# Cross-attention: re-spaced row-maximum matmuls, interleaved with the score matmuls on the tensor engine

A Trainium2 kernel in raw Bass, reviewed for correctness before it was run.

## The reference

~~~python
import numpy as np
import jax
import jax.numpy as jnp
def _softmax(x, axis=-1):
    return jax.nn.softmax(x, axis=axis)
def _gelu(x):
    return jax.nn.gelu(x, approximate=True)
def _silu(x):
    return jax.nn.silu(x)
def _sigmoid(x):
    return jax.nn.sigmoid(x)
def _layernorm(x, axis=-1, eps=1e-05):
    m = jnp.mean(x, axis=axis, keepdims=True)
    v = jnp.var(x, axis=axis, keepdims=True)
    return (x - m) / jnp.sqrt(v + eps)
def _scatter_add(tgt, idx, src, axis=0):
    return tgt.at[idx].add(src)
def _segment_sum(src, seg, n):
    return jax.ops.segment_sum(src, seg, n)
kernel_name = 'mk_decoder_postln_d1_seqx_r4_a0d5a2'
def setup_inputs(seed: int=0):
    np.random.seed(seed)
    _w = jnp.asarray
    def _rec_inputs():
        import jax
        import jax.numpy as jnp
        _rk = jax.random.key(seed)
        x = 7.22e-05 + 1 * jax.random.normal(jax.random.fold_in(_rk, 1), (4, 512, 512), jnp.float32)
        _lenS = 512 - jax.random.randint(jax.random.fold_in(_rk, 7), (4,), 0, max(1, 512 // 4) + 1, jnp.int32)
        _lenS2 = 1024 - jax.random.randint(jax.random.fold_in(_rk, 8), (4,), 0, max(1, 1024 // 4) + 1, jnp.int32)
        _ctx_2048P = jax.random.normal(jax.random.fold_in(_rk, 11), (4, 16, 512), jnp.float32)
        _ctx_2048c = jax.random.dirichlet(jax.random.fold_in(_rk, 511), 0.3 * jnp.ones((16,), jnp.float32), (4, 1024))
        _ctx_2048t = jnp.einsum('bsk,bkd->bsd', _ctx_2048c, _ctx_2048P)
        _ctx_2048t = _ctx_2048t * jax.lax.rsqrt(jnp.mean(jnp.square(_ctx_2048t)) + 1e-12) * 0.953939
        ctx_2048 = 4.13588e-05 + 0.999923 * (_ctx_2048t + 0.3 * jax.random.normal(jax.random.fold_in(_rk, 611), (4, 1024, 512), jnp.float32))
        _validS = jnp.arange(512)[None, :] < _lenS[:, None]
        _validS2 = jnp.arange(1024)[None, :] < _lenS2[:, None]
        _causal = jnp.tril(jnp.ones((512, 512), dtype=bool))
        mask_BxS2_bf1 = jnp.ones((4, 1024), dtype=bool)
        return (x, ctx_2048, mask_BxS2_bf1)
    x, ctx_2048, mask_BxS2_bf1 = _rec_inputs()
    def _L0_attn_setup():
        import jax, jax.numpy as jnp
        import numpy as np
        H = 16
        key = jax.random.key(seed)
        ks = jax.random.split(key, 9)
        L, N, E, I = (512, 2, 512, 512)
        s = 0.02
        return {'query': jax.random.normal(ks[0], (L, N, E), jnp.float32), 'q_proj': jax.random.normal(ks[1], (I, E), jnp.float32) * s, 'q_bias': jax.random.normal(ks[2], (I,), jnp.float32) * s, 'k_proj': jax.random.normal(ks[3], (I, E), jnp.float32) * s, 'k_bias': jax.random.normal(ks[4], (I,), jnp.float32) * s, 'v_proj': jax.random.normal(ks[5], (I, E), jnp.float32) * s, 'v_bias': jax.random.normal(ks[6], (I,), jnp.float32) * s, 'out_proj': jax.random.normal(ks[7], (E, I), jnp.float32) * s, 'out_bias': jax.random.normal(ks[8], (E,), jnp.float32) * s}
    _L0_attn_all = _L0_attn_setup()
    _L0_attn_in = {k: v for k, v in _L0_attn_all.items() if k in ('q_proj', 'q_bias', 'k_proj', 'k_bias', 'v_proj', 'v_bias', 'out_proj', 'out_bias')}
    del _L0_attn_all
    def _L0_xattn_setup():
        import jax, jax.numpy as jnp
        import numpy as np
        import math
        D_MODEL = 512
        N_Q_HEADS = 16
        N_KV_HEADS = 4
        HEAD_DIM = D_MODEL // N_Q_HEADS
        B = 4
        S = 256
        def _alibi_slopes(num_heads):
            n = 2 ** int(math.floor(math.log2(num_heads)))
            m0 = 2.0 ** (-8.0 / n)
            return m0 ** jnp.arange(1, n + 1, dtype=jnp.float32)
        key = jax.random.key(seed)
        ks = jax.random.split(key, 8)
        xavier = lambda k, fi, fo: jax.random.normal(k, (fi, fo), jnp.float32) * math.sqrt(2.0 / (fi + fo))
        return {'query': jax.random.normal(ks[0], (B, S, D_MODEL), jnp.float32), 'key': jax.random.normal(ks[1], (B, S, D_MODEL), jnp.float32), 'value': jax.random.normal(ks[2], (B, S, D_MODEL), jnp.float32), 'mask': jnp.ones((B, S), dtype=bool), 'Wq': xavier(ks[3], D_MODEL, N_Q_HEADS * HEAD_DIM), 'Wk': xavier(ks[4], D_MODEL, N_KV_HEADS * HEAD_DIM), 'Wv': xavier(ks[5], D_MODEL, N_KV_HEADS * HEAD_DIM), 'Wo': xavier(ks[6], D_MODEL, D_MODEL)}
    _L0_xattn_all = _L0_xattn_setup()
    _L0_xattn_in = {k: v for k, v in _L0_xattn_all.items() if k in ('Wq', 'Wk', 'Wv', 'Wo')}
    del _L0_xattn_all
    def _L0_ffn_setup():
        import jax, jax.numpy as jnp
        import numpy as np
        ACT_BITS = 8
        EPS = 1e-05
        def act_quant(x, bits=ACT_BITS):
            qb = float(2 ** (bits - 1))
            scale = qb / jnp.clip(jnp.max(jnp.abs(x), axis=-1, keepdims=True), EPS)
            xq = jnp.clip(jnp.round(x * scale), -qb, qb - 1) / scale
            return x + jax.lax.stop_gradient(xq - x)
        def weight_quant(w):
            scale = 1.0 / jnp.clip(jnp.mean(jnp.abs(w)), EPS)
            wq = jnp.clip(jnp.round(w * scale), -1.0, 1.0) / scale
            return w + jax.lax.stop_gradient(wq - w)
        def fwht(x):
            shape = x.shape
            n = shape[-1]
            x = x.reshape(-1, n)
            h = 1
            while h < n:
                x = x.reshape(-1, n // (2 * h), 2, h)
                a, b = (x[..., 0, :], x[..., 1, :])
                x = jnp.stack([a + b, a - b], axis=-2).reshape(-1, n)
                h *= 2
            return (x * (1.0 / np.sqrt(n)).astype(np.float32)).reshape(shape)
        def bitlinear(x, w):
            return jnp.einsum('bsh,oh->bso', act_quant(x), weight_quant(w))
        def h_bitlinear(x, w):
            return jnp.einsum('bsh,oh->bso', act_quant(fwht(x)), weight_quant(w))
        key = jax.random.key(seed)
        k1, k2, k3, k4 = jax.random.split(key, 4)
        H, I = (512, 2048)
        B, S = (4, 512)
        std_in = 1.0 / np.sqrt(H)
        std_mid = 1.0 / np.sqrt(I)
        return {'x': jax.random.normal(k1, (B, S, H), dtype=jnp.float32), 'w_gate': jax.random.normal(k2, (I, H), dtype=jnp.float32) * std_in, 'w_up': jax.random.normal(k3, (I, H), dtype=jnp.float32) * std_in, 'w_down': jax.random.normal(k4, (H, I), dtype=jnp.float32) * std_mid}
    _L0_ffn_all = _L0_ffn_setup()
    _L0_ffn_in = {k: v for k, v in _L0_ffn_all.items() if k in ('w_gate', 'w_up', 'w_down')}
    del _L0_ffn_all
    return {'x': x, 'ctx_2048': ctx_2048, 'mask_BxS2_bf1': mask_BxS2_bf1, 'L0_attn_q_proj': _L0_attn_in['q_proj'], 'L0_attn_q_bias': _L0_attn_in['q_bias'], 'L0_attn_k_proj': _L0_attn_in['k_proj'], 'L0_attn_k_bias': _L0_attn_in['k_bias'], 'L0_attn_v_proj': _L0_attn_in['v_proj'], 'L0_attn_v_bias': _L0_attn_in['v_bias'], 'L0_attn_out_proj': _L0_attn_in['out_proj'], 'L0_attn_out_bias': _L0_attn_in['out_bias'], 'L0_xattn_Wq': _L0_xattn_in['Wq'], 'L0_xattn_Wk': _L0_xattn_in['Wk'], 'L0_xattn_Wv': _L0_xattn_in['Wv'], 'L0_xattn_Wo': _L0_xattn_in['Wo'], 'L0_ffn_w_gate': _L0_ffn_in['w_gate'], 'L0_ffn_w_up': _L0_ffn_in['w_up'], 'L0_ffn_w_down': _L0_ffn_in['w_down']}
def reference(x, ctx_2048, mask_BxS2_bf1, L0_attn_q_proj, L0_attn_q_bias, L0_attn_k_proj, L0_attn_k_bias, L0_attn_v_proj, L0_attn_v_bias, L0_attn_out_proj, L0_attn_out_bias, L0_xattn_Wq, L0_xattn_Wk, L0_xattn_Wv, L0_xattn_Wo, L0_ffn_w_gate, L0_ffn_w_up, L0_ffn_w_down):
    import jax
    import jax.numpy as jnp
    def _L0_attn_ref(query, q_proj, q_bias, k_proj, k_bias, v_proj, v_bias, out_proj, out_bias):
        import jax, jax.numpy as jnp
        import numpy as np
        H = 16
        L, N, E = query.shape
        h = H
        d = q_proj.shape[0] // h
        scale = d ** (-0.5)
        def split_heads(x):
            return x.reshape(L, N, h, d).transpose(1, 2, 0, 3)
        q = split_heads(query @ q_proj.T + q_bias) * scale
        k = split_heads(query @ k_proj.T + k_bias)
        v = split_heads(query @ v_proj.T + v_bias)
        scores = jnp.einsum('nhld,nhkd->nhlk', q, k)
        causal = jnp.tril(jnp.ones((L, L), dtype=bool))
        scores = jnp.where(causal, scores, jnp.float32(-10000.0))
        attn = jax.nn.softmax(scores, axis=-1)
        ctx = jnp.einsum('nhlk,nhkd->nhld', attn, v)
        ctx = ctx.transpose(2, 0, 1, 3).reshape(L, N, h * d)
        return ctx @ out_proj.T + out_bias
    def _L0_xattn_ref(query, key, value, mask, Wq, Wk, Wv, Wo):
        import jax, jax.numpy as jnp
        import numpy as np
        import math
        D_MODEL = 512
        N_Q_HEADS = 16
        N_KV_HEADS = 4
        HEAD_DIM = D_MODEL // N_Q_HEADS
        B = 4
        S = 256
        def _alibi_slopes(num_heads):
            n = 2 ** int(math.floor(math.log2(num_heads)))
            m0 = 2.0 ** (-8.0 / n)
            return m0 ** jnp.arange(1, n + 1, dtype=jnp.float32)
        b, q_len, d = query.shape
        kv_len = key.shape[1]
        G = N_KV_HEADS
        Hpg = N_Q_HEADS // G
        dh = HEAD_DIM
        Q = (query @ Wq).reshape(b, q_len, G, Hpg, dh)
        K = (key @ Wk).reshape(b, kv_len, G, dh)
        V = (value @ Wv).reshape(b, kv_len, G, dh)
        Q = Q / math.sqrt(dh)
        scores = jnp.einsum('bqghd,bkgd->bghqk', Q, K)
        rel = jnp.arange(kv_len, dtype=jnp.float32)[None, :] - jnp.arange(q_len, dtype=jnp.float32)[:, None]
        m = _alibi_slopes(N_Q_HEADS).reshape(1, G, Hpg, 1, 1)
        scores = scores + m * rel[None, None, None]
        neg = jnp.finfo(scores.dtype).min
        scores = jnp.where(mask[:, None, None, None, :], scores, neg)
        w = jax.nn.softmax(scores, axis=-1)
        out = jnp.einsum('bghqk,bkgd->bqghd', w, V)
        out = out.reshape(b, q_len, G * Hpg * dh)
        return out @ Wo
    def _L0_ffn_ref(x, w_gate, w_up, w_down):
        import jax, jax.numpy as jnp
        import numpy as np
        ACT_BITS = 8
        EPS = 1e-05
        def act_quant(x, bits=ACT_BITS):
            qb = float(2 ** (bits - 1))
            scale = qb / jnp.clip(jnp.max(jnp.abs(x), axis=-1, keepdims=True), EPS)
            xq = jnp.clip(jnp.round(x * scale), -qb, qb - 1) / scale
            return x + jax.lax.stop_gradient(xq - x)
        def weight_quant(w):
            scale = 1.0 / jnp.clip(jnp.mean(jnp.abs(w)), EPS)
            wq = jnp.clip(jnp.round(w * scale), -1.0, 1.0) / scale
            return w + jax.lax.stop_gradient(wq - w)
        def fwht(x):
            shape = x.shape
            n = shape[-1]
            x = x.reshape(-1, n)
            h = 1
            while h < n:
                x = x.reshape(-1, n // (2 * h), 2, h)
                a, b = (x[..., 0, :], x[..., 1, :])
                x = jnp.stack([a + b, a - b], axis=-2).reshape(-1, n)
                h *= 2
            return (x * (1.0 / np.sqrt(n)).astype(np.float32)).reshape(shape)
        def bitlinear(x, w):
            return jnp.einsum('bsh,oh->bso', act_quant(x), weight_quant(w))
        def h_bitlinear(x, w):
            return jnp.einsum('bsh,oh->bso', act_quant(fwht(x)), weight_quant(w))
        gate = bitlinear(x, w_gate)
        up = bitlinear(x, w_up)
        intermediate = jax.nn.silu(gate) * up
        return h_bitlinear(intermediate, w_down)
    x = _layernorm(x + _L0_attn_ref(x, L0_attn_q_proj, L0_attn_q_bias, L0_attn_k_proj, L0_attn_k_bias, L0_attn_v_proj, L0_attn_v_bias, L0_attn_out_proj, L0_attn_out_bias), axis=-1)
    x = _layernorm(x + _L0_xattn_ref(x, ctx_2048, ctx_2048, mask_BxS2_bf1, L0_xattn_Wq, L0_xattn_Wk, L0_xattn_Wv, L0_xattn_Wo), axis=-1)
    x = _layernorm(x + _L0_ffn_ref(x, L0_ffn_w_gate, L0_ffn_w_up, L0_ffn_w_down), axis=-1)
    return x
_drawn_inputs = setup_inputs
def setup_inputs(seed=0):
    import zlib
    import numpy as np
    out = dict(_drawn_inputs(seed))
    spreads = {}
    factors = {'L0_attn_q_proj': 3.892,
     'L0_attn_q_bias': 39.293,
     'L0_attn_k_proj': 3.911,
     'L0_attn_k_bias': 64.0,
     'L0_attn_v_bias': 6.883,
     'L0_attn_out_bias': 3.52}
    for name, (base, spread) in spreads.items():
        noise = np.random.default_rng([zlib.crc32(name.encode()), seed]).standard_normal(out[name].shape)
        drawn = base * np.exp(spread * noise) if base else spread * noise
        out[name] = jnp.asarray(drawn.astype(out[name].dtype))
    for name, factor in factors.items():
        out[name] = (out[name] * factor).astype(out[name].dtype)
    return out
~~~

## The kernel before

This version passed the check below.

Parts that the change does not touch are left out, as marked.

~~~python
import numpy as np
import concourse.bass as bass
from concourse import mybir
from contextlib import ExitStack
F32 = mybir.dt.float32
BF16 = mybir.dt.bfloat16
U8 = mybir.dt.uint8
ACT = mybir.ActivationFunctionType
ALU = mybir.AluOpType
AX = mybir.AxisListType
P = 128
B, S, D = 4, 512, 512
S2 = 1024
H, DH = 16, 32
G = 4
HPG = H // G
I = 2048
KT = D // P
NT = S // P
KVT = S2 // P
MI = I // P
EPS = 1e-5
SCALE = DH ** -0.5
MAGIC = 1.5 * 2.0 ** 23
MASKED = -2.0 ** 100
def self_attention(nc, A, x_sb):
    with ExitStack() as ctx:
        def sb(name, shape, dt=F32):
            return ctx.enter_context(nc.sbuf_tensor("a_" + name, shape, dt))
        def sem(name):
            return ctx.enter_context(nc.semaphore("a_" + name))
# ... lines 32 to 57 left out
        ps_qkv = [ctx.enter_context(nc.psum_tensor(f"a_ps_qkv{n}", [P, D], F32)) for n in range(4)]
        ps_t = ctx.enter_context(nc.psum_tensor("a_ps_t", [P, D], F32))
        ps_o = [ctx.enter_context(nc.psum_tensor(f"a_ps_o{n}", [P, D], F32)) for n in range(2)]
# ... lines 61 to 77 left out
        ROWS = 11
        STEPS_ATT = 4 + 3 * (3 + 9)
        STEPS_LN = B * 4 + 1 + B
        NRING = len(ps_qkv)
# ... lines 82 to 137 left out
        def _(pe):
            def project(i, b, first=False):
                for w in range(3):
                    n = 3 * b + w
                    if not first or n >= NRING:
                        pe.wait_ge(qkv_taken, 3 * B * i + n - NRING + 1)
                    for k in range(KT):
                        last = nc.tensor.matmul(slot(i, n), xT[:, k, b, :], w_qkv[:, k, w * D:(w + 1) * D],
                                                start=k == 0, stop=k == KT - 1)
                    last.then_inc(qkv_done, 1)
            def slot(i, n):
                return ps_qkv[n % 4][:]
            def transpose(i):
                for b in range(B):
# ... lines 152 to 189 left out
        def _(dve):
# ... lines 191 to 196 left out
            def count(ins, other):
                ins.then_inc(other, 1)
            def row(i, b, first=False):
                for w in range(3):
                    n = 3 * b + w
# ... lines 202 to 205 left out
                q, k, v = (qkv[:, w] for w in range(3))
                if not first:
                    dve.wait_ge(t_done, B * i)
                if b == 0:
                    nc.vector.tensor_copy(cx[:, 0, :], v[:, 0, :]).then_inc(ctx_ready, 1)
                    return
                n = b + 1
                pr = prod[:, 0:n, :]
# ... lines 214 to 232 left out
                dve.wait_ge(ctx_ready, B * i + b + 1)
            def norm(i):
                dve.wait_ge(xn_in, 16 * i + 16)
                for b in range(B):
# ... lines 237 to 239 left out
                    link(nc.vector.tensor_tensor(y[:, b, :], y[:, b, :], b_out[:], ALU.add))
                    link(nc.vector.bn_stats(stats[:, b, :], y[:, b, :]))
                link(nc.vector.tensor_tensor(mean[:], stats[:, :, 1], stats[:, :, 4], ALU.add))
                link(nc.vector.tensor_tensor(dif[:], stats[:, :, 1], stats[:, :, 4], ALU.subtract))
                link(nc.vector.tensor_tensor(sq[:], dif[:], dif[:], ALU.mult))
                link(nc.vector.tensor_tensor(var[:], stats[:, :, 2], stats[:, :, 5], ALU.add))
                nc.vector.scalar_tensor_tensor(out=var[:], in0=sq[:], scalar=D / 4.0, in1=var[:], op0=ALU.mult,
                                               op1=ALU.add).then_inc(var_ready, 1)
                link(nc.vector.tensor_scalar(mean[:], mean[:], 0.5, None, ALU.mult))
                dve.wait_ge(std_done, i + 1)
                link(nc.vector.reciprocal(rstd[:], std[:]))
                for b in range(B):
                    link(nc.vector.tensor_scalar(
                        x_sb[:, bass.ds(B * i + b, 1), :].rearrange("p o c -> p (o c)"), y[:, b, :],
                        mean[:, b:b + 1], rstd[:, b:b + 1], ALU.subtract, ALU.mult))
            dve.wait_ge(consts_in, 48)
            for b in range(B):
                row(0, b, True)
            start[0] += done[0]
            done[0] = 0
            def tile(i):
                row(i, 0)
                row(i, 1)
                norm(i - 1)
                row(i, 2)
                row(i, 3)
            tile(1)
            per = done[0]
            start0 = start[0] + per
            with dve.Fori(2, NT) as i:
                start[0] = start0 + (i - 2) * per
                done[0] = 0
                tile(i)
            start[0] = start0 + (NT - 2) * per
            done[0] = 0
            norm(NT - 1)
MASK_ROW = 9
def cross_schedule(turn):
    slots = {n: [] for n in range(BLOCKS + 1)}
    if turn != "first":
        slots[1].append(("den", G - 1, "before"))
        for t in range(NT):
            slots[4 + t].append(("out", t, "before"))
        slots[STD_SLOT + 2].append(("norm", 0, "before"))
    for m in range(MX):
        slots[5 + m * 23 // MX].append(("mx", 1, m))
        if turn != "last":
            slots[BLOCKS // 2 + 4 + m * 23 // MX].append(("mx", 0, m))
    slots[29].append(("ext", 1, 0))
    for u in range(G - 1):
        slots[(u + 1) * BPU + 1].append(("den", u, "now"))
    if turn != "last":
        for kind, n, at in (("T", 0, 11), ("T", 1, 12), ("T", 2, 13), ("T", 3, 14), ("Q", 0, 15), ("Q", 1, 16), ("Q", 2, 18),
                            ("Q", 3, 19), ("K", 0, 21), ("K", 1, 23), ("V", 0, 25), ("V", 1, 27)):
            slots[at].append((kind, n, 0))
        slots[60].append(("ext", 0, 0))
    else:
        slots[BLOCKS].append(("den", G - 1, "end"))
        slots[BLOCKS] += [("out", t, "end") for t in range(NT)] + [("norm", 0, "end")]
    return slots
def job_numbers(slots):
    names = [j for n in sorted(slots) for j in slots[n] if j[0] not in ("mx", "norm")]
    return {j: n for n, j in enumerate(names)}
HALF_HEADS = H // 2
BPU = 2 * KVT
BLOCKS = G * BPU
MX = HALF_HEADS * NT * 2
STD_SLOT = 8
RING = 4
FIRST = [("T", t, 0) for t in range(NT)] + [("Q", g, 0) for g in range(G)] + [("K", c, 0) for c in range(2)] \
    + [("V", c, 0) for c in range(2)]
def cross_attention(nc, A, x_sb):
    with ExitStack() as ctx:
        def sb(name, shape, dt=F32):
            return ctx.enter_context(nc.sbuf_tensor("c_" + name, shape, dt))
        def sem(name):
            return ctx.enter_context(nc.semaphore("c_" + name))
        wq = sb("wq", [P, KT, D])
        wk = sb("wk", [P, KT, P])
        wv = sb("wv", [P, KT, P])
        wo = sb("wo", [P, KT, D])
        ident = sb("ident", [P, P])
        ident_b = sb("ident_b", [P, P], BF16)
        ones = sb("ones", [P, DH])
        eps = sb("eps", [P, 1])
        mask = sb("mask", [B, S2], U8)
        mask_b = sb("mask_b", [B, S2], BF16)
        mask_rows = nc.dram_tensor("mask_rows", [B, S2], BF16, kind="Internal").ap()
        ctxT = sb("ctxT", [P, KT, S2])
        xcur = sb("xcur", [P, NT, D])
        xT = sb("xT", [P, KT, S])
        y = xT
        full = sb("full", [P, 2, S])
        q_hi = sb("q_hi", [P, G, S], BF16)
        q_mid = sb("q_mid", [P, G, S], BF16)
        q_lo = sb("q_lo", [P, G, S], BF16)
        k_hi = sb("k_hi", [P, S2], BF16)
        k_mid = sb("k_mid", [P, S2], BF16)
        k_lo = sb("k_lo", [P, S2], BF16)
        v_next = sb("v_next", [P, KVT, P])
        v = sb("v", [P, KVT, P])
        q1 = sb("q1", [P, 2, HALF_HEADS, S], BF16)
        q2 = sb("q2", [P, 2, HALF_HEADS, S], BF16)
        k1 = sb("k1", [P, 2, 2, S2], BF16)
        k2 = sb("k2", [P, 2, 2, S2], BF16)
        probs = sb("probs", [P, RING, 2 * S])
        acc = sb("acc", [P, HPG, S])
        cT = sb("cT", [P, G, S])
        rden = sb("rden", [P, S])
        mx_parts = sb("mx_parts", [P, NT * HALF_HEADS, 2])
        mx = sb("mx", [P, NT * HALF_HEADS])
        mx_rest = sb("mx_rest", [P, NT * HALF_HEADS])
        mx_split = sb("mx_split", [P, NT * HALF_HEADS, 3], BF16)
# ... lines 353 to 360 left out
        ps_s = [ctx.enter_context(nc.psum_tensor(f"c_ps_s{n}", [P, 2 * S], F32)) for n in range(2)]
        ps_mx = [ctx.enter_context(nc.psum_tensor(f"c_ps_mx{n}", [P, S], F32)) for n in range(2)]
        ps_pv = ctx.enter_context(nc.psum_tensor("c_ps_pv", [P, S], F32))
        ps_job = ctx.enter_context(nc.psum_tensor("c_ps_job", [P, S], F32))
# ... lines 365 to 374 left out
        max_in = [sem(f"max_in{h}") for h in range(2)]
        s_done = sem("s_done")
        exp_done = sem("exp_done")
        summed = sem("summed")
# ... lines 379 to 392 left out
        ADDS = G * (KVT - 2) * 2
        TURNS = ("first", "middle", "last")
        SLOTS = {turn: cross_schedule(turn) for turn in TURNS}
        JOBS = {turn: job_numbers(SLOTS[turn]) for turn in TURNS}
        PRE = len(FIRST) + 1
        S1_IN, S2_IN, MAX_IN, CTX_IN = 16 * (3 * HPG + 3 * 2 + 2), 16 * (3 * HPG + 3 * 2), 16 * HALF_HEADS, 32
        def turn_of(b):
            return "middle" if not isinstance(b, int) else "first" if b == 0 else "last" if b == B - 1 else "middle"
        def job(b, name):
            first, middle = len(JOBS["first"]), len(JOBS["middle"])
            before = 0 if isinstance(b, int) and b == 0 else first + middle * (b - 1)
            return before + PRE + JOBS[turn_of(b)][name]
        def projected(b, kind, n):
            return FIRST.index((kind, n, 0)) if isinstance(b, int) and b == 0 else job(b - 1, (kind, n, 0))
        def summed_group(b, u):
            if u < G - 1:
                return job(b, ("den", u, "now"))
            return job(b, ("den", u, "end")) if turn_of(b) == "last" else job(b + 1, ("den", u, "before"))
        def block_of(n):
            return n // BPU, n % BPU // 2, n % 2
        def add_of(n):
            u, kt, p = block_of(n)
            return ((KVT - 2) * 2) * u + 2 * (max(kt, 1) - 1) + p + 1
        block = ctx.enter_context(nc.Block())
        @block.sync
        def _(sp):
# ... lines 419 to 454 left out
            def batch(b):
                later = not isinstance(b, int)
                last = turn_of(b) == "last"
                value = sp.snap if later else (lambda count: count)
                loads_used = value(projected(b, "V", 1) + 1)
                scores_before = value(BLOCKS * b)
                rows_1 = value(job(b, ("ext", 1, 0)) + 1)
                this = value(b)
                if not last:
                    following = value(b + 1)
                    parts_next = value(6 * b + 12)
                    scores_half = value(BLOCKS * b + BLOCKS // 2)
                    rows_0 = value(job(b, ("ext", 0, 0)) + 1)
                    sp.wait_ge(job_done, loads_used)
                    load(following)
                if later or b:
                    sp.wait_ge(s_done, scores_before)
                stack(this, 1)
                sp.wait_ge(job_taken, rows_1)
                send_max(this, 1)
                if not last:
                    sp.wait_ge(s_done, scores_half)
                    sp.wait_ge(split_ready, parts_next)
                    stack(following, 0)
# ... lines 479 to 485 left out
        def _(pool):
            nc.gpsimd.memset(q2[96:128], 0.0).then_inc(q2_zeroed, 1)
            pool.wait_ge(q2_zeroed, 1)
            def batch(b):
                for n in range(BLOCKS):
                    u, kt, p = block_of(n)
                    if kt in (0, KVT - 1):
                        continue
                    pool.wait_ge(exp_done, BLOCKS * b + n + 1)
                    to = acc[:, 2 * p:2 * p + 2, :]
                    p_new = probs[:, n % RING, :].rearrange("p (h s) -> p h s", h=2)
                    if kt == 1:
                        if p == 0 and u:
                            pool.wait_ge(job_done, summed_group(b, u - 1) + 1)
                        elif p == 0 and turn_of(b) != "first":
                            pool.wait_ge(job_done, job(b, ("den", G - 1, "before")) + 1)
                        old = probs[:, (n - 2) % RING, :].rearrange("p (h s) -> p h s", h=2)
# ... lines 503 to 511 left out
        def _(act):
# ... lines 513 to 516 left out
            for half in range(2):
                act.dma_start(k1[96:128, half], A["k1_ext"]).then_inc(consts_in, 16)
                act.dma_start(k2[96:128, half], A["k2_ext"]).then_inc(consts_in, 16)
            def take(kind, n, at, after_copy=None, after_norms=None):
                act.wait_ge(job_done, at + 1)
                if kind == "T":
                    if n == 0 and after_norms is not None:
                        act.wait_ge(x_ready, NT * after_norms)
                    nc.scalar.copy(xT[:, :, n * P:(n + 1) * P],
                                   ps_job[:].rearrange("p (k t) -> p k t", k=KT)).then_inc(job_taken, 1)
                elif kind == "V":
                    if after_copy is not None:
                        act.wait_ge(v_ready, after_copy)
                    nc.scalar.copy(v_next[:, 4 * n:4 * n + 4, :],
                                   ps_job[:].rearrange("p (k c) -> p k c", k=4)).then_inc(job_taken, 1)
                elif kind == "ext":
                    nc.scalar.copy(mx_rows[:, n, :], ps_job[:].bitcast(BF16)[0:3 * HALF_HEADS, 0:S]).then_inc(job_taken, 1)
            def take_parts(b, kind, n, at):
# ... lines 535 to 545 left out
            def take_v(b):
                if not isinstance(b, int) or b:
                    act.wait_ge(job_taken, projected(b, "V", 1) + 1)
                nc.scalar.copy(v[:], v_next[:]).then_inc(v_ready, 1)
            def side(b, slot):
                for kind, n, m in SLOTS[turn_of(b)][slot]:
                    if kind in ("Q", "K"):
                        take_parts(b + 1, kind, n, job(b, (kind, n, m)))
                    elif kind in ("T", "V"):
                        take(kind, n, job(b, (kind, n, m)), b + 1,
                             None if isinstance(b, int) and b == 0 else b)
                    elif kind == "ext":
                        if n == 0:
                            act.wait_ge(max_in[0], MAX_IN * b + MAX_IN)
                        elif not isinstance(b, int) or b:
                            act.wait_ge(max_in[1], MAX_IN * b)
                        take(kind, n, job(b, (kind, n, m)))
# ... lines 563 to 573 left out
            def batch(b):
                for n in range(BLOCKS):
                    act.wait_ge(s_done, BLOCKS * b + n + 1)
                    if n >= RING:
                        old = n - RING
# ... lines 579 to 582 left out
                        else:
                            act.wait_ge(summed, ADDS * b + add_of(old))
                    elif turn_of(b) != "first":
                        old = n - RING
                        act.wait_ge(pv_done, G * KVT * b + old // 2 + 1)
# ... lines 588 to 592 left out
                    if n % BPU == 1 and n > BPU:
                        take_group(b, n // BPU - 1)
                    elif n == 1 and turn_of(b) != "first":
                        take_group(b - 1, G - 1)
                        take_v(b)
                    side(b, n)
                    if n == STD_SLOT and turn_of(b) != "first":
                        root(b - 1)
                if turn_of(b) == "last":
                    take_group(b, G - 1)
                    side(b, BLOCKS)
                    root(b)
            def root(b):
# ... lines 606 to 613 left out
        def _(pe):
            def do_job(b, kind, n, at):
                if not (isinstance(at, int) and at == 0):
                    pe.wait_ge(job_taken, at)
                if kind == "T":
                    if n == 0:
                        pe.wait_ge(ctx_in, CTX_IN * b + CTX_IN)
                    for k in range(KT):
                        i = nc.tensor.transpose(ps_job[:, k * P:(k + 1) * P], xcur[:, n, k * P:(k + 1) * P], ident[:])
                elif kind == "Q":
                    for k in range(KT):
                        i = nc.tensor.matmul(ps_job[:], wq[:, k, n * P:(n + 1) * P], xT[:, k, :], start=k == 0, stop=k == KT - 1)
                elif kind == "K":
                    for k in range(KT):
                        i = nc.tensor.matmul(ps_job[:], wk[:, k, :], ctxT[:, k, n * S:(n + 1) * S],
                                             start=k == 0, stop=k == KT - 1)
                elif kind == "V":
                    for t in range(4):
                        for k in range(KT):
                            i = nc.tensor.matmul(ps_job[:, t * P:(t + 1) * P], ctxT[:, k, (4 * n + t) * P:(4 * n + t + 1) * P],
                                                 wv[:, k, :], start=k == 0, stop=k == KT - 1)
                elif kind == "ext":
                    pe.wait_ge(mx_split_ready, (2 * b + 1) if n == 0 else 2 * b + 2)
                    for t in range(NT):
                        i = nc.tensor.transpose(ps_job[:].bitcast(BF16)[0:3 * HALF_HEADS, t * P:(t + 1) * P],
                                                mx_split[:, t * HALF_HEADS:(t + 1) * HALF_HEADS, :]
                                                .rearrange("p h s -> p (h s)"), ident_b[:])
                elif kind == "den":
                    pe.wait_ge(summed, ADDS * b + (KVT - 2) * 2 * (n + 1))
                    for j in range(HPG):
                        nc.tensor.matmul(ps_job[32 * j:32 * j + 32, :], ones[:], acc[:, j, :], start=True, stop=False)
                    for j in range(HPG):
                        i = nc.tensor.matmul(ps_job[32 * j:32 * j + 32, :], ones[:],
                                             probs[:, (BPU - 2 + j // 2) % RING, (j % 2) * S:(j % 2 + 1) * S],
                                             start=False, stop=True)
                elif kind == "out":
                    if n == 0:
                        pe.wait_ge(group_ready, G * b + G)
                    for g in range(G):
                        i = nc.tensor.matmul(ps_job[:], cT[:, g, n * P:(n + 1) * P], wo[:, g, :], start=g == 0, stop=g == G - 1)
                i.then_inc(job_done, 1)
            def maxima(b, half, m):
                h, t, c = m // (2 * NT), m // 2 % NT, m % 2
                if m == 0:
                    pe.wait_ge(stack1_in[half], S1_IN * b + S1_IN)
                seq = 2 * MX * b + MX * half + m
                if m >= 2 or not (isinstance(b, int) and b == 0 and half == 0):
                    pe.wait_ge(mx_taken, seq - 1)
                nc.tensor.matmul(ps_mx[m % 2][:], q1[:, half, h, t * P:(t + 1) * P], k1[:, half, h // HPG, c * S:(c + 1) * S],
                                 start=True, stop=True).then_inc(mx_done, 1)
            def side(b, slot):
                for kind, n, m in SLOTS[turn_of(b)][slot]:
                    if kind == "mx":
                        maxima(b if n == 1 else b + 1, n, m)
                    elif kind != "norm":
                        following = kind in ("T", "Q", "K", "V") or (kind == "ext" and n == 0)
                        of = b + 1 if following else b - 1 if m == "before" else b
                        do_job(of, kind, n, job(b, (kind, n, m)))
            def values(b, t):
                u, kt = t // KVT, t % KVT
                pe.wait_ge(exp_done, BLOCKS * b + 2 * t + 2)
                if kt == 0 and (u or not isinstance(b, int) or b):
                    pe.wait_ge(pv_taken, G * b + u)
                if kt == 0 and u == 0:
                    pe.wait_ge(v_ready, b + 1)
                for j in range(HPG):
                    i = nc.tensor.matmul(ps_pv[32 * j:32 * j + 32, :], v[:, kt, 32 * u:32 * u + 32],
                                         probs[:, (2 * t + j // 2) % RING, (j % 2) * S:(j % 2 + 1) * S],
                                         start=kt == 0, stop=kt == KVT - 1)
                i.then_inc(pv_done, 1)
            def batch(b):
                for n in range(BLOCKS):
                    u, kt, p = block_of(n)
                    half = u // 2
                    if n % (BLOCKS // 2) == 0:
                        pe.wait_ge(stack1_in[half], S1_IN * b + S1_IN)
                        pe.wait_ge(stack2_in[half], S2_IN * b + S2_IN)
                        pe.wait_ge(max_in[half], MAX_IN * b + MAX_IN)
                    if n >= 2 or not isinstance(b, int) or b:
                        pe.wait_ge(exp_done, BLOCKS * b + n - 1)
                    for jj in range(2):
                        h = (u % 2) * HPG + 2 * p + jj
                        nc.tensor.matmul(ps_s[n % 2][:, jj * S:(jj + 1) * S], k1[:, half, u % 2, kt * P:(kt + 1) * P],
                                         q1[:, half, h, :], start=True, stop=False)
                        i = nc.tensor.matmul(ps_s[n % 2][:, jj * S:(jj + 1) * S], k2[:, half, u % 2, kt * P:(kt + 1) * P],
                                             q2[:, half, h, :], start=False, stop=True)
                    i.then_inc(s_done, 1)
                    if p == 1 and n > 1:
                        values(b, n // 2 - 1)
                    elif p == 1 and turn_of(b) != "first":
                        values(b - 1, BLOCKS // 2 - 1)
                    side(b, n)
                if turn_of(b) == "last":
                    values(b, BLOCKS // 2 - 1)
                    side(b, BLOCKS)
            pe.wait_ge(weights_in, 64)
            pe.wait_ge(consts_in, 16 * 8)
            pe.wait_ge(small_set, 2)
            for at, (kind, n, m) in enumerate(FIRST):
                do_job(0, kind, n, at)
            for m in range(MX):
                maxima(0, 0, m)
            do_job(0, "ext", 0, len(FIRST))
            batch(0)
            with pe.Fori(1, B - 1) as b:
                batch(b)
            batch(B - 1)
        @block.vector
        def _(dve):
            done, start = [0], [0]
            def link(ins):
                done[0] += 1
                ins.then_inc(step, 1)
                dve.wait_ge(step, start[0] + done[0])
            def split(b, kind, n):
                s = n if kind == "Q" else G + n
                hi, mid, lo = (t[:, n, :] for t in (q_hi, q_mid, q_lo)) if kind == "Q" else \
                    (t[:, n * S:(n + 1) * S] for t in (k_hi, k_mid, k_lo))
                dve.wait_ge(full_ready, 6 * b + s + 1)
                dve.wait_ge(job_taken, projected(b, kind, n) + 1)
                link(nc.vector.tensor_tensor(full[:, s % 2, :], full[:, s % 2, :], hi, ALU.subtract))
                link(nc.vector.tensor_copy(mid, full[:, s % 2, :]))
                nc.vector.tensor_tensor(lo, full[:, s % 2, :], mid, ALU.subtract).then_inc(split_ready, 1)
            def maxima(b, half, m):
                h, t, c = m // (2 * NT), m // 2 % NT, m % 2
                seq = 2 * MX * b + MX * half + m
                dve.wait_ge(mx_done, seq + 1)
                nc.vector.tensor_reduce(out=mx_parts[:, t * HALF_HEADS + h, c:c + 1], in_=ps_mx[m % 2][:], axis=AX.X,
                                        op=ALU.max).then_inc(mx_taken, 1)
            def split_max(b, half, sent=None):
                seq = 2 * MX * b + MX * half
                dve.wait_ge(mx_taken, seq + MX)
                parts = mx_split[:]
                link(nc.vector.tensor_tensor(mx[:], mx_parts[:, :, 0], mx_parts[:, :, 1], ALU.max))
                if sent is not None:
                    dve.wait_ge(job_done, sent + 1)
                link(nc.vector.tensor_scalar(parts[:, :, 0], mx[:], -1.0, None, ALU.mult))
                link(nc.vector.scalar_tensor_tensor(out=mx_rest[:], in0=mx[:], scalar=-1.0, in1=parts[:, :, 0],
                                                    op0=ALU.mult, op1=ALU.subtract))
                link(nc.vector.tensor_copy(parts[:, :, 1], mx_rest[:]))
# ... lines 754 to 762 left out
            def x_of(b, t):
                return x_sb[:, bass.ds(t * B + b, 1), :].rearrange("p o d -> p (o d)")
            def residual(b, t):
                at = job(b, ("out", t, "end")) if turn_of(b) == "last" else job(b + 1, ("out", t, "before"))
                dve.wait_ge(job_done, at + 1)
                nc.vector.tensor_tensor(y[:, t, :], ps_job[:], x_of(b, t), ALU.add).then_inc(job_taken, 1)
                dve.wait_ge(job_taken, at + 1)
                link(nc.vector.bn_stats(stats[:, t, :], y[:, t, :]))
            def variance(b):
# ... lines 772 to 775 left out
                nc.vector.scalar_tensor_tensor(out=var[:], in0=sq[:], scalar=D / 4.0, in1=var[:], op0=ALU.mult,
                                               op1=ALU.add).then_inc(var_ready, 1)
                link(nc.vector.tensor_scalar(mean[:], mean[:], 0.5, None, ALU.mult))
            def norm(b):
                dve.wait_ge(std_done, b + 1)
                link(nc.vector.reciprocal(rstd[:], std[:]))
# ... lines 782 to 784 left out
                dve.wait_ge(x_ready, NT * b + NT)
            def side(b, slot):
                for kind, n, m in SLOTS[turn_of(b)][slot]:
                    if kind == "mx":
                        maxima(b if n == 1 else b + 1, n, m)
                        if m == MX - 1:
                            if n == 0:
                                split_max(b + 1, 0, job(b, ("ext", 1, 0)))
                            elif turn_of(b) == "first":
                                split_max(b, 1, PRE - 1)
                            else:
                                split_max(b, 1, job(b - 1, ("ext", 0, 0)))
                    elif kind in ("Q", "K"):
                        split(b + 1, kind, n)
                    elif kind == "den":
                        group(b - 1 if m == "before" else b, n)
                    elif kind == "out":
                        of = b - 1 if m == "before" else b
                        residual(of, n)
                        if n == NT - 1:
                            variance(of)
                    elif kind == "norm":
                        norm(b - 1 if m == "before" else b)
            def batch(b):
                for n in range(BLOCKS + 1):
                    side(b, n)
            dve.wait_ge(consts_in, 16 * 8)
# ... lines 812 to 814 left out
            for kind, n, m in FIRST:
                if kind in ("Q", "K"):
                    split(0, kind, n)
            for m in range(MX):
                maxima(0, 0, m)
            split_max(0, 0)
            start[0] += done[0]
            done[0] = 0
            batch(0)
            first = start[0] + done[0]
            per = 6 + 2 * 6 + 2 * 4 + NT
            with dve.Fori(1, B - 1) as b:
                start[0] = first + (b - 1) * per
                done[0] = 0
                batch(b)
            assert done[0] == per, done[0]
            start[0] = first + (B - 2) * per
            done[0] = 0
            batch(B - 1)
def quantize_weights(nc, A, w_sb, w_mean):
    with ExitStack() as ctx:
        def sb(name, shape, dt=F32):
            return ctx.enter_context(nc.sbuf_tensor("w_" + name, shape, dt))
        def sem(name):
            return ctx.enter_context(nc.semaphore("w_" + name))
        N = D * I // P
# ... lines 841 to 844 left out
        ps = ctx.enter_context(nc.psum_tensor("w_ps", [P, 512], F32))
# ... lines 846 to 875 left out
        def _(dve):
            nc.vector.memset(ones[:], 1.0).then_inc(ones_set, 1)
            for m in range(3):
# ... lines 879 to 888 left out
                dve.wait_ge(biased, m + 1)
                nc.vector.tensor_scalar(w_sb[m][:], w, MAGIC, None, ALU.subtract).then_inc(written, 1)
def feed_forward(nc, A, x_sb, w_sb, w_mean, out):
    with ExitStack() as ctx:
        def sb(name, shape, dt=F32):
            return ctx.enter_context(nc.sbuf_tensor("f_" + name, shape, dt))
        def sem(name):
            return ctx.enter_context(nc.semaphore("f_" + name))
        TILES = NT * B
        CH = I // D
# ... lines 899 to 940 left out
        ps_g = ctx.enter_context(nc.psum_tensor("f_ps_g", [P, D], F32))
        ps_u = ctx.enter_context(nc.psum_tensor("f_ps_u", [P, D], F32))
        ps_y = ctx.enter_context(nc.psum_tensor("f_ps_y", [P, I], F32))
        ps_job = [ctx.enter_context(nc.psum_tensor(f"f_ps_job{n}", [P, D], F32)) for n in range(2)]
# ... lines 945 to 965 left out
        SMALL = 10
        block = ctx.enter_context(nc.Block())
        LAST_TURNS = 2
# ... lines 969 to 974 left out
        FILL = 3
        BANK = {"mixed": (0, 1, 0, 1), "x": (0,), "y": (1, 0), "down": (1,)}
        def without_x(j):
            return max(0, j - (TILES - 3)) if isinstance(j, int) else 0
        def place(j, kind, n):
            has_x = not isinstance(j, int) or j + 3 < TILES
            return {"mixed": n, "x": 4, "y": 4 + has_x + n, "down": 6 + has_x}[kind]
        def job_at(j, kind, n=0):
            return FILL + 8 * j - without_x(j) + place(j, kind, n)
        def taken_at(j, kind, n=0):
            return FILL + 7 * j - without_x(j) + place(j, kind, n)
        def bank(kind, n=0):
            return ps_job[BANK[kind][n]]
        @block.sync
        def _(sp):
# ... lines 990 to 1101 left out
        def _(pe):
            def bank_free(j, kind, n=0):
                if (kind, n) == ("mixed", 1):
                    if not isinstance(j, int) or j:
                        pe.wait_ge(down_taken, j)
                elif (kind, n) == ("mixed", 0):
                    pe.wait_ge(job_taken, taken_at(j, "mixed", 0))
                else:
# ... lines 1110 to 1113 left out
                    pe.wait_ge(job_taken, taken_at(j, *before) + 1)
            def transpose_x(j, p, segment=None):
                pe.wait_ge(xq_ready, j + 1)
                if segment is not None:
                    bank_free(segment, "x")
                elif j:
                    pe.wait_ge(job_taken, j)
                for k in range(KT):
# ... lines 1122 to 1192 left out
        def _(dve):
# ... lines 1194 to 1198 left out
            def x_of(j):
                return x_sb[:, bass.ds(j, 1), :].rearrange("p o d -> p (o d)") if not isinstance(j, int) else x_sb[:, j, :]
            def quantize_x(j, p):
                c = slice(p, p + 1)
# ... lines 1203 to 1207 left out
                link(nc.vector.tensor_scalar(x_rounded[:], x_of(j), x_rec[:, c], MAGIC, ALU.mult, ALU.add))
                link(nc.vector.tensor_scalar(gate_scale[:, c], x_step[:, c], w_mean[:, 0:1], None, ALU.mult))
                if not isinstance(j, int) or j >= 2:
                    dve.wait_ge(job_done, before_x(j))
# ... lines 1212 to 1249 left out
            def residual(j, p):
# ... lines 1251 to 1256 left out
                nc.vector.bn_stats(stats[:, p, :], z[:, p, :]).then_inc(stats_ready, 1)
            def norm(j, p):
                dve.wait_ge(rstd_step, SMALL * j + SMALL)
                if not isinstance(j, int) or j >= 2:
# ... lines 1261 to 1301 left out
            PER_TURN = 2 * (4 + 1 + 5)
# ... lines 1303 to 1309 left out
def build(nc, A, out):
    with ExitStack() as ctx:
        x_sb = ctx.enter_context(nc.sbuf_tensor("x_sb", [P, NT * B, D], F32))
        self_attention(nc, A, x_sb)
        cross_attention(nc, A, x_sb)
        w_sb = [ctx.enter_context(nc.sbuf_tensor(f"w_{n}", [P, D * I // P], BF16)) for n in ("gate", "up", "down")]
        w_mean = ctx.enter_context(nc.sbuf_tensor("w_mean", [P, 3], F32))
        quantize_weights(nc, A, w_sb, w_mean)
        feed_forward(nc, A, x_sb, w_sb, w_mean, out)
def kernel(**inputs):
# ... lines 1320 to 1365 left out
    for name, a in arrays.items():
        a = _np.ascontiguousarray(a)
        maps["in_" + name] = a
        A[name] = nc.dram_tensor("in_" + name, a.shape, _mybir.dt.from_np(a.dtype), kind="ExternalInput").ap()
    out = nc.dram_tensor("out_0", (B, S, D), F32, kind="ExternalOutput").ap()
# ... lines 1371 to 1374 left out
~~~

## The change

The cross-attention loop computes row maxima for a later half of heads while the current half's scores run. The change spreads the 64 maximum matmuls of each half over 24 block slots instead of 23, so each slot carries two or three. On the tensor engine the first goes between the two score pairs of a block, the second after them, and any third after the value matmuls. The vector engine can then reduce one bank while the tensor engine keeps working. The slot lists are sorted with maxima first, so the vector engine consumes them in the order in which they are issued.

~~~diff
--- before.py
+++ after.py
@@ -281,11 +281,11 @@
         for t in range(NT):
             slots[4 + t].append(("out", t, "before"))
         slots[STD_SLOT + 2].append(("norm", 0, "before"))
     for m in range(MX):
-        slots[5 + m * 23 // MX].append(("mx", 1, m))
+        slots[MX_FROM[1] + m * MX_SPAN // MX].append(("mx", 1, m))
         if turn != "last":
-            slots[BLOCKS // 2 + 4 + m * 23 // MX].append(("mx", 0, m))
+            slots[MX_FROM[0] + m * MX_SPAN // MX].append(("mx", 0, m))
     slots[29].append(("ext", 1, 0))
     for u in range(G - 1):
         slots[(u + 1) * BPU + 1].append(("den", u, "now"))
     if turn != "last":
@@ -295,16 +295,18 @@
         slots[60].append(("ext", 0, 0))
     else:
         slots[BLOCKS].append(("den", G - 1, "end"))
         slots[BLOCKS] += [("out", t, "end") for t in range(NT)] + [("norm", 0, "end")]
-    return slots
+    return {n: sorted(slots[n], key=lambda j: j[0] != "mx") for n in slots}
 def job_numbers(slots):
     names = [j for n in sorted(slots) for j in slots[n] if j[0] not in ("mx", "norm")]
     return {j: n for n, j in enumerate(names)}
 HALF_HEADS = H // 2
 BPU = 2 * KVT
 BLOCKS = G * BPU
 MX = HALF_HEADS * NT * 2
+MX_SPAN = 24
+MX_FROM = (BLOCKS // 2 + 4, 5)
 STD_SLOT = 8
 RING = 4
 FIRST = [("T", t, 0) for t in range(NT)] + [("Q", g, 0) for g in range(G)] + [("K", c, 0) for c in range(2)] \
     + [("V", c, 0) for c in range(2)]
@@ -660,13 +662,14 @@
                 if m >= 2 or not (isinstance(b, int) and b == 0 and half == 0):
                     pe.wait_ge(mx_taken, seq - 1)
                 nc.tensor.matmul(ps_mx[m % 2][:], q1[:, half, h, t * P:(t + 1) * P], k1[:, half, h // HPG, c * S:(c + 1) * S],
                                  start=True, stop=True).then_inc(mx_done, 1)
+            def some_maxima(b, slot, first, end):
+                for kind, half, m in [j for j in SLOTS[turn_of(b)][slot] if j[0] == "mx"][first:end]:
+                    maxima(b if half == 1 else b + 1, half, m)
             def side(b, slot):
                 for kind, n, m in SLOTS[turn_of(b)][slot]:
-                    if kind == "mx":
-                        maxima(b if n == 1 else b + 1, n, m)
-                    elif kind != "norm":
+                    if kind not in ("mx", "norm"):
                         following = kind in ("T", "Q", "K", "V") or (kind == "ext" and n == 0)
                         of = b + 1 if following else b - 1 if m == "before" else b
                         do_job(of, kind, n, job(b, (kind, n, m)))
             def values(b, t):
@@ -696,13 +699,16 @@
                         nc.tensor.matmul(ps_s[n % 2][:, jj * S:(jj + 1) * S], k1[:, half, u % 2, kt * P:(kt + 1) * P],
                                          q1[:, half, h, :], start=True, stop=False)
                         i = nc.tensor.matmul(ps_s[n % 2][:, jj * S:(jj + 1) * S], k2[:, half, u % 2, kt * P:(kt + 1) * P],
                                              q2[:, half, h, :], start=False, stop=True)
-                    i.then_inc(s_done, 1)
+                        if jj:
+                            i.then_inc(s_done, 1)
+                        some_maxima(b, n, jj, jj + 1)
                     if p == 1 and n > 1:
                         values(b, n // 2 - 1)
                     elif p == 1 and turn_of(b) != "first":
                         values(b - 1, BLOCKS // 2 - 1)
+                    some_maxima(b, n, 2, None)
                     side(b, n)
                 if turn_of(b) == "last":
                     values(b, BLOCKS // 2 - 1)
                     side(b, BLOCKS)
~~~

## The check

The check is the build for the chip, then a run in the instruction-level simulator with its race detector on. The run must end, and the outputs must be finite and agree with the reference within bounds. The ways it can end:

A. it passes
B. a data race: two accesses to the same memory (SBUF, PSUM or DRAM) that nothing orders, a PSUM bank conflict among them
C. a semaphore race: a wait that different increments can meet, or an increment or clear that is not ordered with a wait and can change what the wait sees
D. deadlock or hang: instructions wait on each other for ever, whether the build finds the cycle, the simulator stops, or the run times out
E. NaN or inf turns up in an output or on the way
F. wrong values: finite, but they differ from the reference by more than the check allows
G. a read of memory that was never written or still holds another tile's data, or an access out of bounds
H. the build refuses the kernel: no space, an operand or instruction that the hardware rules do not allow, or a check of the builder such as low-precision accumulation
I. the chip stops the program with an error

## The review, before the run

**Schedule range.** `MX` = 8·4·2 = 64 and `BLOCKS` = 64, so `m * MX_SPAN // MX` is floor(3m/8), running 0 to 23 in a 3,3,2 pattern.
- Half 1 fills slots 5–28 and half 0 fills slots 36–59. They never share a slot.
- `("ext", 1, 0)` stays at 29 and `("ext", 0, 0)` at 60, each one slot after the last maximum.
- `split_max` runs at m = 63, in slots 28 and 59. No other job sits in those slots.

**Coverage on PE.** The slices `[0:1]`, `[1:2]` and `[2:None]` cover each slot's list once, in ascending m. `side` no longer issues "mx", so nothing is issued twice. `seq` still counts 128 per batch.

**Job numbers.** The sort is stable, and `job_numbers` skips "mx" and "norm". Every `job(...)` value that PE, ACT, DVE, Pool and SP wait on is therefore unchanged.

**PE/DVE order (highest risk).** PE now issues all of a slot's maxima before its jobs. The third maximum waits `mx_taken >= seq - 1`, so DVE must already have taken the slot's first.
- In slots 5–7, "out" used to precede "mx". With that order DVE would sit in `residual` waiting for an "out" that PE issues after the third maximum, which is a cycle in the three-maximum slots.
- The sort removes it: DVE takes the maxima, then runs `residual`. In slot 5, m = 2 needs m = 0 taken, which needs only `residual` 0 from slot 4. PE finished that job earlier.
- In slot 10, `norm` now follows the maxima. It needs `std_done` from ACT's `root` after block 8. ACT's T copy in slot 11 waits on `x_ready`, and no PE maximum up to that slot depends on that copy.
- In slots 17 and 49, maxima already preceded "den" in the list.

**s_done now sits behind a maximum.** The second score pair of block n follows one maximum. That maximum needs m−2 taken, which is in slot n−1, so DVE has finished the jobs of slot n−2. Those rest on ACT at block n−2, whose scores are complete. No path returns to `s_done` of block n.
- At slot 5, m = 0 waits `stack1_in[1]`. In SP's `batch`, the visible waits before that stack are `job_done >= loads_used` (not in the last turn) and `s_done >= BLOCKS * b` (not in batch 0).
- At slot 36, m = 0 waits `stack1_in[0]` for the following batch. It needs `ext` 1 taken (slot 29), `s_done` at 64b+32, and `split_ready` at 6b+12 (slot 23). All of these precede slot 36.

**Third maximum after `values`.** `values` at odd n needs `exp_done` through block n−1. At slot 17 it still precedes "den". The first values of a group wait `pv_taken` at block 16u+3, two slots after the group job.

**PSUM.** The eight banks are full: 4 score, 2 maximum, 1 value, 1 job. A score pair's two accumulating matmuls stay adjacent. The maximum falls between two closed groups in different banks, so it cannot clear a live partial sum. `ps_mx[m % 2]` is rewritten only after reduction m−2.

**Reuse of q1/k1.** Half-1 maxima end at slot 28, and their overwrite waits for all 64 scores. Half-0 maxima end at slot 59, and their overwrite waits for `s_done` 32 blocks into the next batch. Both waits come later in PE order than the last read.

**mx_parts and mx_split.** `split_max` reads the parts through linked steps before the next half's reductions begin. It waits for the earlier `ext` job before rewriting `mx_split`.

**s_done count.** `if jj:` gives one increment per block, on the last score matmul, as before.

**Link count.** No linked instruction was added or removed, so `done[0] == per` still holds.

**Names.** `MX_SPAN` and `MX_FROM` are defined at module level below the function. They are read only when `cross_attention` runs.

**Numerics.** Operands and reductions are unchanged.

**Least trusted.** Slots 5–7, where "out" and maxima share a slot, together with the unseen bodies of `stack`, `load` and `group`. A hidden wait there on a later score block would hang.

Chances: A 93%, B 2%, C 1%, D 3%, E 0%, F 0.5%, G 0%, H 0.5%, I 0%.

Forecast: A.

## The result

The version passed the check.

## An earlier try

An earlier version of this change deadlocked:

~~~text
DeadlockException: Deadlock detected!
simulate(): machine quiescent with 7 timeline(s) still parked — deadlock:
  core 0 I-10802: parked on SemWait { wait: SyncWait { sync_type: semaphore, id: 136, ant_name: Some("c_job_done"), wait_mode: sem_ge_reg, wait_value: None, wait_reg: Some("DVE_tmp_7214") }, receive_overhead_ns: 11 }
  core 0 I-1387: parked on SemWait { wait: SyncWait { sync_type: semaphore, id: 137, ant_name: Some("c_job_taken"), wait_mode: sem_ge_reg, wait_value: None, wait_reg: Some("SP_tmp_1384") }, receive_overhead_ns: 0 }
  core 0 I-1691: parked on SemWait { wait: SyncWait { sync_type: semaphore, id: 132, ant_name: Some("c_exp_done"), wait_mode: sem_ge_reg, wait_value: None, wait_reg: Some("Pool_tmp_1687") }, receive_overhead_ns: 8 }
  core 0 I-2555: parked on SemWait { wait: SyncWait { sync_type: semaphore, id: 131, ant_name: Some("c_s_done"), wait_mode: sem_ge_reg, wait_value: None, wait_reg: Some("Activation_tmp_2551") }, receive_overhead_ns: 4 }
  core 0 I-4656: parked on DeviceAcquire { device: Engine { engine: PE, component: WAIT_STAGE }, role: OTHER, parts: DeviceParts { mask: 65535, mode: 0 } }
[cut]
~~~

From that version to this one:

~~~diff
--- before.py
+++ after.py
@@ -290,19 +290,19 @@
         slots[(u + 1) * BPU + 1].append(("den", u, "now"))
     if turn != "last":
         for kind, n, at in (("T", 0, 11), ("T", 1, 12), ("T", 2, 13), ("T", 3, 14), ("Q", 0, 15), ("Q", 1, 16), ("Q", 2, 18),
                             ("Q", 3, 19), ("K", 0, 21), ("K", 1, 23), ("V", 0, 25), ("V", 1, 27)):
             slots[at].append((kind, n, 0))
         slots[60].append(("ext", 0, 0))
     else:
         slots[BLOCKS].append(("den", G - 1, "end"))
         slots[BLOCKS] += [("out", t, "end") for t in range(NT)] + [("norm", 0, "end")]
-    return slots
+    return {n: sorted(slots[n], key=lambda j: j[0] != "mx") for n in slots}
 def job_numbers(slots):
     names = [j for n in sorted(slots) for j in slots[n] if j[0] not in ("mx", "norm")]
     return {j: n for n, j in enumerate(names)}
 HALF_HEADS = H // 2
 BPU = 2 * KVT
 BLOCKS = G * BPU
 MX = HALF_HEADS * NT * 2
 MX_SPAN = 24
 MX_FROM = (BLOCKS // 2 + 4, 5)
~~~

## Which parts matter

Each of these was run through the same check:

- the change without its part at lines 285 to 287 (from `slots[5 + m * 23 // MX].append(("mx", 1, m))`) of the kernel before: passed the check
- the change without its part at lines 299 to 299 (from `return slots`) of the kernel before: deadlocked ("DeadlockException: Deadlock detected! / simulate(): machine quiescent with 7 timeline(s) still parked — deadlock: /   core 0 I-10802: parked on SemWait { wait: SyncWait { sync_type: semaphore, id: 136, ant_name: Some("c_job_done"), wait_mode: sem_ge_reg, wait_value: None, wait_reg: Some("DVE_tmp_7214") }, receive_overhead_ns: 11 }")
- the change without its part at lines 700 to 700 (from `i.then_inc(s_done, 1)`) of the kernel before: deadlocked ("DeadlockException: Deadlock detected! / simulate(): machine quiescent with 52 timeline(s) still parked — deadlock: /   core 0 I-1252: parked on SemWait { wait: SyncWait { sync_type: semaphore, id: 137, ant_name: Some("c_job_taken"), wait_mode: sem_ge_imm, wait_value: Some(27), wait_reg: None }, receive_overhead_ns: 0 }")

## Why

**The vector engine's order must match the tensor engine's new order.** This is the place the runs decide.
- The vector engine walks a slot's list in order. The tensor engine now issues a slot's maxima early: `some_maxima(b, n, jj, jj + 1)` inside the score loop, then `some_maxima(b, n, 2, None)`, and only then `side(b, n)` with the jobs.
- `return {n: sorted(slots[n], key=lambda j: j[0] != "mx") for n in slots}` puts the maxima first for the vector engine too.

**What the missing sort does.** With `m * MX_SPAN // MX` = floor(3m/8), slot 5 holds m = 0, 1, 2 and slot 6 holds m = 3, 4, 5. In every turn but the first, the unsorted lists begin with `("out", 1, "before")` and `("out", 2, "before")`.
- In tensor-engine order at slot 5, the third maximum stands before `do_job` for "out" 1. It waits with `pe.wait_ge(mx_taken, seq - 1)`, which needs m = 0 reduced.
- In vector-engine order, `residual` 1 stands before the reduction of m = 0. It waits with `dve.wait_ge(job_done, at + 1)`.
- So the tensor engine waits for the vector engine to reduce m = 0, and the vector engine waits for the tensor engine to finish "out" 1. Neither can move.

The earlier try differs from this version only in the sort, and it deadlocked. The run without line 299 deadlocked with the same first parked instruction. That instruction is a `c_job_done` wait through `DVE_tmp_7214`, a register wait, which fits the `Fori` body. The tool text does not name the slot; slot 5 of the first loop trip comes from reading the code.

Slot 7 holds only m = 6 and 7, so it has no third maximum to close a cycle. In slots such as 17, "den" was already listed after the maxima.

**Every maximum must be issued.** The slices `[0:1]`, `[1:2]` and `[2:None]` cover a slot's list once. The run without the part at line 700 drops the first two per slot.
- In batch 0 the first half-1 maximum on the tensor engine is then m = 2, with `seq` = 66, which waits for `mx_taken` to reach 65.
- Only the 64 maxima issued before `batch(0)` have been taken. The vector engine waits for `mx_done` to reach 65 before it reduces m = 0, so both stop.
- The printed wait for 27 on `c_job_taken`, whose engine the text does not name, fits SP's wait for `rows_1`. `("ext", 1, 0)` is job 13 of the first turn, 13 jobs precede it in `PRE`, and `rows_1` is 26 + 1. That job needs all the maxima.

This run says nothing about moving the `s_done` increment, because it removed the maxima at the same time.

**The 24-slot span.** It is a pacing choice for this check: the kernel passed with the old lines 285 to 287, which use 23.

**Job numbers.** The sort is stable and `job_numbers` skips "mx" and "norm", so `job(...)` values stay as they were.

**`s_done` count.** `if jj:` keeps one increment per block. Without it there would be two per block, and the scalar engine's `s_done` wait for `BLOCKS * b + n + 1` could pass before that block's scores are complete (not run).

**Banks.** `ps_mx[m % 2]` is rewritten only after reduction m−2. The maximum between score pairs follows a group closed by `stop=True` and writes another bank.

**Not settled.** No run isolates the maximum placed before the second score pair, the place of the third maximum after `values`, or the filter in `side`. Whether the kernel became faster is not shown.

## On a chip

The pass shows that one simulated order ends with values within bounds; no chip run and no timing is shown. The Trainium skill, page "VectorE: DVE Perf Modes", warns of a trn2 bug in which high-rate semaphore increments from one engine can deadlock another. This loop increments `mx_done`, `mx_taken` and `s_done` densely, and nothing shown tests that on silicon.

## The review in hindsight

The forecast was right. The deciding step was in the section on tensor-engine and vector-engine order: "DVE would sit in `residual` waiting for an "out" that PE issues after the third maximum, which is a cycle in the three-maximum slots", followed by "The sort removes it". Both runs without the sort deadlocked with the vector engine parked on `c_job_done`, as that step describes.

The review also put its least trust in slots 5–7, where, by the code, the fault of the earlier try sits. Counting the list per slot narrows this to slots 5 and 6, since slot 7 has two maxima. The wording "three-maximum slots" already allows that.

Its arguments on `s_done` behind a maximum and on `stack1_in` are consistent with the pass, but no run tests them alone. One slip: it says that `values` at odd n needs `exp_done` "through block n−1". With t = n // 2 − 1, the wait for `BLOCKS * b + 2 * t + 2` is for n − 1 blocks of the batch, so through block n−2. The conclusion does not depend on it.

## What to carry to other kernels

When two engines walk one schedule list and a change makes one of them issue some entries earlier, check whether the other engine's order must change too. Then check each group with more entries than buffers: with two banks, the third entry waits for the first to be taken, and any wait the consumer meets before that first entry can close a cycle. When issue is split over several slices, confirm that the slices cover the list exactly once, because a missing producer leaves the later counts short: a wait may never be met, or may be met by another producer's increment.
